# A change to a kernel

A Trainium2 kernel in raw Bass. Each change is traced through the code before it is run; then its result is given, and at the end why.

## The inputs

From the reference program:

~~~python
kernel_name = 'mk_adaln_ffn_d2_seqx_r4_0c89f5'
~~~

The reference program's inputs, by name, type and shape:

~~~text
x: float32 [4, 512, 512]
fside_BxSxS_0: float32 [4, 512, 512]
cond_512: float32 [4, 128]
L0_cond_w: float32 [512]
L0_cond_u: float32 [512]
L0_ffn_gate_w: float32 [8, 512]
L0_ffn_router_bias: float32 [8]
L0_ffn_W1: float32 [8, 512, 352]
L0_ffn_W3: float32 [8, 512, 352]
L0_ffn_W2: float32 [8, 352, 512]
L0_ffn_sw1: float32 [704, 512]
L0_ffn_sw3: float32 [704, 512]
L0_ffn_sw2: float32 [512, 704]
L1_cond_w: float32 [512]
L1_cond_u: float32 [512]
L1_ffn_gate_w: float32 [14, 512]
L1_ffn_cls_w: float32 [14, 512]
L1_ffn_extra_scale: float32 [14]
L1_ffn_extra_bias: float32 [14]
L1_ffn_wg: float32 [14, 352, 512]
L1_ffn_wu: float32 [14, 352, 512]
L1_ffn_wd: float32 [14, 512, 352]
L1_ffn_sg: float32 [704, 512]
L1_ffn_su: float32 [704, 512]
L1_ffn_sd: float32 [512, 704]
~~~

## The kernel

This version passes the check below. Parts that the changes do not touch are left out, as marked.

~~~python
from contextlib import ExitStack
import numpy as np
import concourse.bass as bass
from concourse import mybir
P = 128
B, T, D = 4, 512, 512
N = B * T
NT = N // P
C = D // P
F = 352
FC = -(-F // P)
EXPERTS = (8, 14)
K = 2
SLOTS = tuple((N * K + (P - 1) * e) // P for e in EXPERTS)
UP = C * 2 * F
WC = UP + FC * D
PIECES = ((0, UP // 2), (UP // 2, UP), (UP, WC))
NP, UPP = len(PIECES), 2
UP_PIECES, DOWN_PIECES = range(UPP), range(UPP, NP)
EM, SM = max(EXPERTS), max(SLOTS)
LAYERS = len(EXPERTS)
NW = LAYERS * B * C
AHEAD_X = 4
SLOT_UNITS = (SLOTS[0] - 3) // 4
SLOT_ROUNDS = SLOT_UNITS // 2
LATE = NW // 2 - SLOT_UNITS
HALVES = 2 * NT
assert SLOT_UNITS % 2
E30 = float(np.float32(np.exp(np.float32(30.0))))
def build(nc, x, kt, cond, wdec, ub, gates, bias, scale1, wts, out):
    f32, i32, f32r = mybir.dt.float32, mybir.dt.int32, mybir.dt.float32r
    ALU, ACT, AX = mybir.AluOpType, mybir.ActivationFunctionType, mybir.AxisListType
    ds = bass.ds
    ctx = ExitStack()
    with ctx:
        def sb(name, shape, dt=f32):
            return ctx.enter_context(nc.sbuf_tensor(name, shape, dt))
        def ps(name):
            return ctx.enter_context(nc.psum_tensor(name, [P, 512], f32))
        def sem(name):
            return ctx.enter_context(nc.semaphore(name))
        base_d = nc.dram_tensor("base_d", [N + P, D], f32, kind="Internal").ap()
        x1_d = nc.dram_tensor("x1_d", [N + P, D], f32, kind="Internal").ap()
        acc_d = (x1_d, out)
        xacc_raw = sb("xacc_raw", [P, NT * D + WC])
        xacc = xacc_raw[:, 0:NT * D].rearrange("p (t d) -> p t d", t=NT)
# ... lines 47 to 52 left out
        before = sb("before", [P, P])
# ... lines 54 to 61 left out
        gTl = sb("gTl", [P, FC * P], f32r)
        yb = [sb(f"yb{i}", [P, D]) for i in range(2)]
        btok = yb
        kb = [sb(f"kb{i}", [P, T]) for i in range(2)]
        ek = [sb(f"ek{i}", [P, T]) for i in range(2)]
        euk = [sb(f"euk{i}", [P, T]) for i in range(2)]
        ekv, eukv = sb("ekv", [P, T]), sb("eukv", [P, T])
# ... lines 69 to 83 left out
        iota_s = sb("iota_s", [P, SM])
        seg = sb("seg", [P, EM, NT])
        rA, rB, rC, rD = sb("rA", [P, D]), fwd, rec, bTs
# ... lines 87 to 101 left out
        def in_slot(l):
            n = SLOTS[l]
            return flat_ratio[:, K * NT * P:K * NT * (P + 2 * n)].rearrange("p (k a s) -> p k a s", k=K * NT, a=2)
        slot_w = sb("slot_w", [P, SM])
        slot_f = sb("slot_f", [P, 2, SM])
        slot_i = sb("slot_i", [P, SM], i32)
        CHANGED, ORD, UPCODE, DOWNCODE, OTHER, BUF = range(6)
        BUF1 = 1024
        tab = sb("tab", [P, 5, SM], i32)
        tabf = sb("tabf", [P, 6, SM])
        chosen = sb("chosen", [P, EM + 3], i32)
        h1 = [ps(f"h1_{i}") for i in range(2)]
        h3 = [ps(f"h3_{i}") for i in range(2)]
        XT, GT, Y, LG = ps("XT"), ps("GT"), ps("Y"), ps("LG")
# ... lines 116 to 125 left out
        down_hi = [sem(f"down_hi{l}") for l in range(LAYERS)]
        down_lo = [sem(f"down_lo{l}") for l in range(LAYERS)]
        xs_in = [sem(f"xs_in{i}") for i in range(AHEAD_X)]
        y_out = sem("y_out")
        raw_landed = sem("raw_landed")
        acc_out = sem("acc_out")
        k_in = [sem(f"k_in{i}") for i in range(2)]
        base_out = [sem(f"base_out{i}") for i in range(2)]
# ... lines 134 to 140 left out
        y_copied = sem("y_copied")
# ... lines 142 to 155 left out
        act_on, pool_on, pe_on = sem("act_on"), sem("pool_on"), sem("pe_on")
        U = [0, 2 * NT + SLOTS[0]]
        X = [0, 2 * NT + SLOTS[0]]
        V = [0, NT + SLOTS[0]]
        W = [0, 3 * NP]
        def static_buffer(m):
            return WC if m // NP % 3 == 1 else 0
        finish_in = {t: 2 * t - 3 for t in range(2, NT - 2)} | {NT - 2: HALVES - 8, NT - 1: HALVES - 8}
        split_in = {t: 2 * t - 3 for t in range(2, NT)}
# ... lines 165 to 174 left out
        FOUR, SIX = ((1, 2), (3, 4), (5,), (6, 7)), ((1,), (2,), (3,), (4,), (5,), (6, 7))
# ... lines 176 to 185 left out
        def turn_parts(l, h, point):
            return points[l].get((h, point), (0, ()))
        block = ctx.enter_context(nc.Block())
        @block.sync
        def _(sp):
            def load_w(l, e, p, loaded):
                lo, hi = PIECES[p]
                sp.dma_start(raw[:, lo:hi], wts[l][ds(e, 1), :, lo:hi].rearrange("e p n -> (e p) n")).then_inc(loaded[p], 16)
            def load_x(l, t):
                sp.dma_start(xacc[:, t, :], (x, x1_d)[l][t * P:(t + 1) * P, :]).then_inc(xacc_in[t], 16)
            def store_base(l, t, q):
                sp.wait_ge(xT_sb, q + (2 * NT * l + 1))
                sp.dma_start(base_d[t * P:(t + 1) * P, :], btok[t % 2][:, :]).then_inc(base_out[t % 2], 16)
            def store_acc(l, t):
                sp.wait_ge(y_added, NT * l + t + 2)
                sp.dma_start(acc_d[l][t * P:(t + 1) * P, :], xacc[:, t, :]).then_inc(acc_out, 16)
            def load_ahead(l, s, pieces):
                changed = sp.value_load(tab[0:1, CHANGED, ds(s, 1)])
                with sp.If(changed > 0):
                    o = sp.value_load(tab[0:1, ORD, ds(s, 1)], min_val=0, max_val=EM - 1)
                    e = sp.value_load(chosen[0:1, ds(o + 3, 1)], min_val=0, max_val=EXPERTS[l] - 1)
                    at = sp.value_load(tab[0:1, OTHER, ds(s, 1)], min_val=0, max_val=WC)
                    for p in pieces:
                        lo, hi = PIECES[p]
                        if p < UPP:
                            sp.wait_ge(up_lo[l], o * UPP + (p + 2))
                        else:
                            sp.wait_ge(down_lo[l], o + 2)
                        sp.wait_ge(ex_in[l][p], o * 16 + 32)
                        sp.dma_start(xacc_raw[:, ds(at + (RAW1 + lo), hi - lo)],
                                     wts[l][ds(e, 1), :, lo:hi].rearrange("e p n -> (e p) n")).then_inc(ex_in[l][p], 16)
            for l in range(LAYERS):
                E, NS = EXPERTS[l], SLOTS[l]
# ... lines 219 to 230 left out
                else:
                    o = sp.value_load(tab[0:1, ORD, SLOTS[0] - 1:SLOTS[0]], min_val=0, max_val=EM - 1)
                    for p in range(NP):
                        sp.wait_ge(ex_in[0][p], o * 16 + 48)
                        load_w(l, E, p, dw_in)
                    sp.wait_ge(acc_out, 16 * NT)
                    sp.wait_ge(y_out, 16 * SLOTS[0])
                    for t in range(4):
                        load_x(l, t)
                for p in range(NP):
                    sp.wait_ge(dw_lo, W[l] + p + 1)
                    load_w(l, E + 1, p, dw_in)
                for t in range(4, NT):
                    load_x(l, t)
                if l == 0:
                    sp.wait_ge(consts, 1)
# ... lines 247 to 265 left out
                third = sp.value_load(chosen[0:1, 2:3], min_val=0, max_val=E - 1)
                sp.wait_ge(acc_out, 16 * NT * (l + 1))
                for p in range(NP):
                    lo, hi = PIECES[p]
                    sp.wait_ge(ex_in[l][p], 16)
                    sp.dma_start(xacc_raw[:, RAW1 + lo:RAW1 + hi],
                                 wts[l][ds(third, 1), :, lo:hi].rearrange("e p n -> (e p) n")).then_inc(ex_in[l][p], 16)
                load_ahead(l, 0, UP_PIECES)
                load_ahead(l, 1, UP_PIECES)
                with sp.Fori(0, NS - 2) as s:
                    load_ahead(l, s + 2, UP_PIECES)
                    load_ahead(l, s, DOWN_PIECES)
                for s in range(NS - 2, NS):
                    load_ahead(l, s, DOWN_PIECES)
            sp.wait_ge(y_out, 16 * (SLOTS[0] + SLOTS[1]))
            sp.wait_ge(acc_out, 16 * NT * LAYERS)
            sp.wait_ge(spare_zero, 48)
        @block.gpsimd
        def _(pool):
            for n in range(2):
                pool.dma_start(kb[n][:, :], kt[n, :, :]).then_inc(k_in[n], 16)
            nc.gpsimd.memset(zrow[:, :], 0.0).then_inc(consts, 1)
            nc.gpsimd.memset(ones[:, :], 1.0).then_inc(consts, 1)
            nc.gpsimd.memset(ident[:, :], 0.0).then_inc(consts, 1)
            pool.wait_ge(consts, 3)
            nc.gpsimd.affine_select(out=ident[:, :], in_=ident[:, :], compare_op=ALU.not_equal, fill=1.0, base=0,
                                    pattern=[[-1, P]], channel_multiplier=1).then_inc(consts, 1)
            nc.gpsimd.affine_select(out=before[:, :], in_=ones[:, :], compare_op=ALU.is_gt, fill=0.0, base=0,
                                    pattern=[[1, P]], channel_multiplier=-1).then_inc(consts, 1)
            def iota(dst, pattern, base=0, by_row=0):
                nc.gpsimd.iota(dst, pattern, base=base, channel_multiplier=by_row,
                               allow_small_or_imprecise_dtypes=True).then_inc(consts, 1)
            iota(iota_e[:, :], [[1, EM]])
            iota(rows_j[:, :], [[P, NT]])
# ... lines 300 to 304 left out
            def clamp(n, par):
                pool.wait_ge(exp_k, n + 1)
                pool.sem_inc(pool_on, 1)
                nc.gpsimd.tensor_scalar(ek[par][:, :], ek[par][:, :], E30, None, ALU.min).then_inc(min_k, 1)
                pool.wait_ge(exp_u, n + 1)
                pool.sem_inc(pool_on, 1)
                nc.gpsimd.tensor_scalar(euk[par][:, :], euk[par][:, :], E30, None, ALU.min).then_inc(min_u, 1)
            def products(n, par, load=True):
                pool.wait_ge(min_k, n + 1)
                if not (isinstance(n, int) and n == 0):
                    pool.wait_ge(wkv, n)
                nc.gpsimd.tensor_tensor(ekv[:, :], ek[par][:, :], kb[par][:, :], ALU.mult).then_inc(kv, 1)
                pool.wait_ge(min_u, n + 1)
                nc.gpsimd.tensor_tensor(eukv[:, :], euk[par][:, :], kb[par][:, :], ALU.mult).then_inc(ukv, 1)
                if load:
                    pool.wait_ge(ukv, n + 1)
                    pool.wait_ge(kv, n + 1)
                    pool.dma_start(kb[par][:, :], kt[ds(n + 2, 1), :, :].rearrange("n p t -> (n p) t")).then_inc(k_in[par], 16)
            def add_den(n, par):
                pool.wait_ge(min_u, n + 1)
                pool.wait_ge(den_sum, n + 1)
                nc.gpsimd.tensor_tensor(rec[:, :], rec[:, :], euk[par][:, :], ALU.add).then_inc(den, 1)
            def add_num(n):
                pool.wait_ge(num_sum, n + 1)
                pool.wait_ge(ukv, n + 1)
                nc.gpsimd.tensor_tensor(fwd[:, :], fwd[:, :], eukv[:, :], ALU.add).then_inc(num, 1)
            def gather(l, s):
                if s < AHEAD_X:
                    pool.wait_ge(slots_known, l + 1)
                    pool.wait_ge(x_lo, V[l] + NT)
                    pool.wait_ge(xT_ps, X[l] + 2 * NT)
                    for par in range(2):
                        pool.wait_ge(base_out[par], 16 * (NT // 2) * (l + 1))
                else:
                    pool.wait_ge(xT_ps, X[l] + 2 * NT + s - AHEAD_X + 1)
                if l == 0 and s == 0:
                    pool.wait_ge(spare_zero, 48)
                nc.gpsimd.indirect_dma_start(xs[s % AHEAD_X], None, base_d[:, :],
                                             bass.IndirectOffsetOnAxis(ap=slot_i[:, s:s + 1], axis=0)).then_inc(xs_in[s % AHEAD_X], 16)
            def add_rows(l, s):
                pool.wait_ge(y_copied, l * SLOTS[0] + s + 1)
                if s == 0:
                    pool.wait_ge(acc_out, 16 * NT * (l + 1))
                if l or s:
                    pool.wait_ge(y_out, 16 * (l * SLOTS[0] + s))
                nc.gpsimd.indirect_dma_start(acc_d[l][:, :], bass.IndirectOffsetOnAxis(ap=slot_i[:, s:s + 1], axis=0),
                                             yb[s % 2][:, :], None, compute_op=ALU.add).then_inc(y_out, 16)
            clamp(0, 0)
            for n in range(NW // 2):
                products(n, n % 2)
# ... lines 355 to 357 left out
            for l in range(LAYERS):
                NS = SLOTS[l]
# ... lines 360 to 384 left out
            for p in range(NP):
                pool.wait_ge(ex_in[LAYERS - 1][p], o * 16 + 48)
                pool.sem_inc(raw_landed, 1)
        @block.scalar
        def _(act):
            def exps(n, par):
                act.wait_ge(k_in[par], 16 * (n // 2 + 1) if isinstance(n, int) else n * 8 + (16 - 8 * par))
                if not (isinstance(n, int) and n < 2):
                    act.wait_ge(wkv, n - 1)
                nc.scalar.activation(ek[par][:, :], kb[par][:, :], ACT.Exp).then_inc(exp_k, 1)
                nc.scalar.activation(euk[par][:, :], kb[par][:, :], ACT.Exp, bias=ul[:, ds(n, 1)]).then_inc(exp_u, 1)
            def part(l, kind, t):
                q = use_of[kind, t]
                if kind == "x":
                    act.wait_ge(xT_ps, q + (X[l] + 1))
                    if t >= 4:
                        act.wait_ge(x_lo, t + (V[l] - 3))
                    nc.scalar.activation(bT[t % 4], XT[:, :], ACT.Tanh, scale=0.5).then_inc(xT_sb, 1)
                else:
                    act.wait_ge(xT_ps, q + (X[l] + 1))
                    par = t % 2
                    if t >= 2:
                        act.wait_ge(base_out[par], 16 * (l * NT // 2 + t // 2))
                    elif l:
                        act.wait_ge(y_out, 16 * SLOTS[0])
                    nc.scalar.activation(btok[par][:, :], XT[:, :], ACT.Copy).then_inc(xT_sb, 1)
            def split_tile(l, t):
                act.wait_ge(bT_sb, t + (NT * l + 1))
                if t >= 2:
                    act.wait_ge(h3_ps, t * 2 + (U[l] - 2))
                elif l:
                    act.wait_ge(h3_ps, U[l])
                nc.scalar.activation(xTh[t % 2][:, :], bT[t % 4], ACT.Copy).then_inc(x_hi, 1)
            def silu(u, par):
                act.wait_ge(h1_ps, u + 1)
                nc.scalar.activation(g[par][:, 0:F], h1[par][:, 0:F], ACT.Silu).then_inc(silu_sb, 1)
            def split_g(u):
                act.wait_ge(gT_ps, u + 1)
                nc.scalar.activation(gTh[:, :], GT[:, 0:FC * P], ACT.Copy).then_inc(gT_hi, 1)
            def split_slot(l, s, par):
                act.wait_ge(xT_ps, s + (X[l] + 2 * NT + 1))
                if isinstance(s, int) and s == 0:
                    act.wait_ge(h3_ps, U[l] + 2 * NT - 2)
                else:
                    act.wait_ge(h3_ps, s + (U[l] + 2 * NT - 1))
                nc.scalar.activation(xTh[par][:, :], XT[:, :], ACT.Copy).then_inc(x_hi, 1)
            def copy_y(l, s, par, first=False):
                act.wait_ge(unit_done, U[l] + 2 * NT + s + 1)
                if first:
                    act.wait_ge(base_out[par], 16 * (NT // 2) * (l + 1))
                    act.wait_ge(slots_known, l + 1)
                else:
                    act.wait_ge(y_out, 16 * l * SLOTS[0] + 16 * (s - 1))
                nc.scalar.activation(yb[par][:, :], Y[:, :], ACT.Copy, scale=slot_w[:, ds(s, 1)]).then_inc(y_copied, 1)
            def static_hi(m):
                p, (lo, hi), at = m % NP, PIECES[m % NP], static_buffer(m)
                act.wait_ge(dw_in[p], 16 * (m // NP + 1))
                nc.scalar.activation(w_hi[:, at + lo:at + hi], raw[:, lo:hi], ACT.Copy).then_inc(dw_hi, 1)
            def changed(s):
                return act.value_load(tab[0:1, CHANGED, ds(s, 1)])
            def split_w(l, s, pieces, is_changed):
                with act.If(is_changed > 0):
                    o = act.value_load(tab[0:1, ORD, ds(s, 1)], min_val=0, max_val=EM - 1)
                    at = act.value_load(tab[0:1, OTHER, ds(s, 1)], min_val=0, max_val=WC)
                    for p in pieces:
                        lo, hi = PIECES[p]
                        act.wait_ge(ex_in[l][p], o * 16 + 16)
                        act.sem_inc(act_on, 1)
                        nc.scalar.activation(w_hi[:, ds(at + lo, hi - lo)], xacc_raw[:, ds(at + (RAW1 + lo), hi - lo)],
                                             ACT.Copy).then_inc(up_hi[l] if p < UPP else down_hi[l], 1)
            act.wait_ge(wkv_p_in, 48)
            nc.scalar.activation(wl[:, :, :], wl[:, :, :], ACT.Exp).then_inc(astep, 1)
            act.wait_ge(astep, 1)
            nc.scalar.activation(wl[:, :, :], wl[:, :, :], ACT.Exp, scale=-1.0).then_inc(astep, 1)
            act.wait_ge(step, 1)
            nc.scalar.activation(tf[:, :], tf[:, :], ACT.Tanh, scale=0.5).then_inc(astep, 1)
            for n in range(2):
                exps(n, n)
            for l in range(LAYERS):
                NS = SLOTS[l]
# ... lines 465 to 504 left out
                def route(l):
                    n = NT * EXPERTS[l]
                    act.wait_ge(rt_dve, 3 * l + 1)
                    if l == 0:
                        nc.scalar.activation(rB[:, 0:n], rA[:, 0:n], ACT.Tanh, scale=0.5).then_inc(rt_act, 1)
                    else:
                        nc.scalar.activation(rB[:, 0:n].rearrange("p (t e) -> p t e", t=NT),
                                             rA[:, 0:2 * n].rearrange("p (t e) -> p t e", t=NT)[:, :, EM:], ACT.Tanh, scale=0.5).then_inc(rt_act, 1)
                        act.wait_ge(rt_dve, 6)
                        nc.scalar.activation(rB[:, 0:n], rB[:, 0:n], ACT.Exp).then_inc(rt_act, 1)
                for h in range(HALVES):
                    turn(h)
# ... lines 517 to 523 left out
                for m in range(2 * NP + UPP, 3 * NP):
                    static_hi(W[l] + m)
                u0 = U[l] + 2 * NT
                def slot(s, par, silu_of=True, x_of=True, first=False):
                    here = changed(s)
                    if silu_of:
                        ahead = changed(s + 2)
                    split_g(s + u0)
                    if silu_of:
                        split_w(l, s + 2, UP_PIECES, ahead)
                    split_w(l, s, DOWN_PIECES, here)
                    if x_of:
                        split_slot(l, s + 3, 1 - par)
                    if silu_of:
                        silu(s + (u0 + 2), par)
                    copy_y(l, s, par, first)
                def slot_of(s, first=False):
                    slot(s, s % 2, s + 2 < NS, s + 3 < NS, first)
                for s in range(2):
                    split_slot(l, s, s)
                silu(u0, 0)
# ... lines 545 to 548 left out
                for s in range(2):
                    slot_of(s, first=True)
                if l == 0:
                    with act.Fori(0, SLOT_ROUNDS) as i:
                        for k in range(8):
                            slot(i * 8 + (2 + k), k % 2)
                            if k % 4 == 0:
                                exps(i * 2 + (NW // 2 + 1 + k // 4), (k // 4 + 1) % 2)
                    for s in range(2 + 8 * SLOT_ROUNDS, NS):
                        slot_of(s)
                        if s == 2 + 8 * SLOT_ROUNDS:
                            exps(NW // 2 + SLOT_UNITS, 1)
                else:
                    rounds = (NS - 5) // 2
                    with act.Fori(0, rounds) as i:
                        for k in range(2):
                            slot(i * 2 + (2 + k), k)
                    for s in range(2 + 2 * rounds, NS):
                        slot_of(s)
        @block.vector
        def _(dve):
            done = {"n": 0}
            def link(ins):
                done["n"] += 1
                ins.then_inc(step, 1)
                dve.wait_ge(step, done["at"] + done["n"])
            done["at"] = 0
            def enter(i, per_round):
                done["base"], done["outer"], done["n"] = done["n"], done["at"], 0
                done["at"] = i * per_round + done["base"]
            def leave(rounds, per_round):
                assert done["n"] == per_round, done["n"]
                done["at"], done["n"] = done["outer"], done["base"] + rounds * per_round
            flat_dec = dec[:, :, :, :].rearrange("p l b c -> p (l b c)")
            flat_osc = osc[:, :, :, :].rearrange("p l b c -> p (l b c)")
            WKV_LINKS = 5
            def wkv_part(n, par, q, part):
                dec_n, osc_n = flat_dec[:, ds(n, 1)], flat_osc[:, ds(n, 1)]
                if part in (1, 3):
                    src = ek[par] if part == 1 else ekv
                    if part == 1:
                        if not (isinstance(n, int) and n == 0):
                            dve.wait_ge(wkv, n)
                        dve.wait_ge(min_k, n + 1)
                    else:
                        dve.wait_ge(den_sum, n + 1)
                        dve.wait_ge(kv, n + 1)
                    nc.vector.tensor_tensor_scan(fwd[:, :], dec_n.to_broadcast([P, T]), src[:, :], 0.0, ALU.mult, ALU.add)
                    link(nc.vector.tensor_tensor_scan(bwd[:, 0:T][:, ::-1], dec_n.to_broadcast([P, T]),
                                                      src[:, ::-1], 0.0, ALU.mult, ALU.add))
                elif part == 2:
                    nc.vector.scalar_tensor_tensor(rec[:, :], bwd[:, 1:T + 1], dec_n, fwd[:, :], ALU.mult, ALU.add).then_inc(den_sum, 1)
                elif part == 4:
                    nc.vector.scalar_tensor_tensor(fwd[:, :], bwd[:, 1:T + 1], dec_n, fwd[:, :], ALU.mult, ALU.add).then_inc(num_sum, 1)
                elif part in (5, 6):
                    if part == 5:
                        dve.wait_ge(den, n + 1)
                        link(nc.vector.tensor_scalar(rec[:, :], rec[:, :], 1e-8, None, ALU.max))
                    half = slice((part - 5) * T // 2, (part - 4) * T // 2)
                    link(nc.vector.reciprocal(rec[:, half], rec[:, half]))
                else:
                    dve.wait_ge(num, n + 1)
                    nc.vector.scalar_tensor_tensor(flat_ratio[:, ds(q * T, T)], fwd[:, :], osc_n, rec[:, :],
                                                   ALU.mult, ALU.mult).then_inc(wkv, 1)
            def finish(l, t):
                b, j = t // 4, t % 4
                dve.wait_ge(xT_sb, use_of["x", t] + (2 * NT * l + 1))
                dve.wait_ge(wkv, l * NW // 2 + b * C + C)
                nc.vector.scalar_tensor_tensor(bT[j].rearrange("p (c t) -> p c t", c=C), bT[j].rearrange("p (c t) -> p c t", c=C), 1.0,
                                               ratio[:, ds(b, 1), :, j * P:(j + 1) * P].rearrange("p a c t -> p (a c) t"),
                                               ALU.add, ALU.mult).then_inc(bT_sb, 1)
            def split_tile(l, t):
                dve.wait_ge(x_hi, t + (V[l] + 1))
                nc.vector.tensor_tensor(xTl[t % 2][:, :], bT[t % 4], xTh[t % 2][:, :].bitcast(f32), ALU.subtract).then_inc(x_lo, 1)
            def split_slot(l, s, par):
                dve.wait_ge(x_hi, s + (V[l] + NT + 1))
                nc.vector.tensor_tensor(xTl[par][:, :], XT[:, :], xTh[par][:, :].bitcast(f32), ALU.subtract).then_inc(x_lo, 1)
            def split_g(u):
                dve.wait_ge(gT_hi, u + 1)
                nc.vector.tensor_tensor(gTl[:, :], GT[:, 0:FC * P], gTh[:, :].bitcast(f32), ALU.subtract).then_inc(gT_lo, 1)
            def static_lo(m):
                p, (lo, hi), at = m % NP, PIECES[m % NP], static_buffer(m)
                dve.wait_ge(dw_hi, m + 1)
                nc.vector.tensor_tensor(w_lo[:, at + lo:at + hi], raw[:, lo:hi],
                                        w_hi[:, at + lo:at + hi].bitcast(f32), ALU.subtract).then_inc(dw_lo, 1)
            def changed(s):
                return dve.value_load(tab[0:1, CHANGED, ds(s, 1)])
            def split_w(l, s, pieces, is_changed):
                with dve.If(is_changed > 0):
                    o = dve.value_load(tab[0:1, ORD, ds(s, 1)], min_val=0, max_val=EM - 1)
                    at = dve.value_load(tab[0:1, OTHER, ds(s, 1)], min_val=0, max_val=WC)
                    for p in pieces:
                        lo, hi = PIECES[p]
                        if p < UPP:
                            dve.wait_ge(up_hi[l], o * UPP + (p + 1))
                        else:
                            dve.wait_ge(down_hi[l], o + 1)
                        nc.vector.tensor_tensor(w_lo[:, ds(at + lo, hi - lo)], xacc_raw[:, ds(at + (RAW1 + lo), hi - lo)],
                                                w_hi[:, ds(at + lo, hi - lo)].bitcast(f32),
                                                ALU.subtract).then_inc(up_lo[l] if p < UPP else down_lo[l], 1)
            def gate(u, par):
                dve.wait_ge(silu_sb, u + 1)
                dve.wait_ge(h3_ps, u + 1)
                nc.vector.tensor_tensor(g[par][:, 0:F], g[par][:, 0:F], h3[par][:, 0:F], ALU.mult).then_inc(g_sb, 1)
            def add_shared(l, t):
                dve.wait_ge(unit_done, U[l] + 2 * t + 2)
                dve.wait_ge(xacc_in[t], 16 * (l + 1))
                nc.vector.tensor_tensor(xacc[:, t, :], xacc[:, t, :], Y[:, :], ALU.add).then_inc(y_added, 1)
# ... lines 657 to 659 left out
            def route_scores(l):
                E = EXPERTS[l]
# ... lines 662 to 670 left out
                else:
# ... lines 672 to 677 left out
                    link(nc.vector.tensor_reduce(m16[0][:, :], b3, AX.X, ALU.max))
                    nc.vector.tensor_tensor(b3, b3, wide(1, m16[0]), ALU.subtract).then_inc(rt_dve, 2)
                    dve.wait_ge(rt_act, 3)
                    link(nc.vector.tensor_reduce(m16[0][:, :], b3, AX.X, ALU.add))
# ... lines 682 to 708 left out
            def place_tables(l):
                E, NS = EXPERTS[l], SLOTS[l]
                over = lambda a, n: a[:, 0:E].rearrange("p (a e) -> p a e", a=1).to_broadcast([P, n, E])
                by_slot = lambda n: iota_s[:, 0:n].rearrange("p (s a) -> p s a", a=1).to_broadcast([P, n, E])
                counts, ntiles, ends, filled = cnt
                dve.wait_ge(rt_pe, 2 * l + 1)
                link(nc.vector.tensor_copy(et(l, rA), LG[:, 256:256 + NT * E].rearrange("p (t e) -> p e t", t=NT)))
                link(nc.vector.tensor_tensor_scan(rC[:, 0:NT * E], seg[:, :, :].rearrange("p e t -> p (e t)")[:, 0:NT * E],
                                                  rA[:, 0:NT * E], 0.0, ALU.mult, ALU.add))
                link(nc.vector.tensor_copy(counts[:, 0:E], et(l, rC)[:, :, NT - 1]))
                link(nc.vector.tensor_tensor(et(l, rB), counts[:, 0:E].rearrange("p (e a) -> p e a", a=1).to_broadcast([P, E, NT]),
                                             rows_j[:, :].rearrange("p (a t) -> p a t", a=1).to_broadcast([P, E, NT]), ALU.is_gt))
                link(nc.vector.tensor_reduce(ntiles[:, 0:E], et(l, rB), AX.X, ALU.add))
                link(nc.vector.tensor_tensor_scan(ends[:, 0:E], ones[:, 0:E], ntiles[:, 0:E], 0.0, ALU.mult, ALU.add))
                link(nc.vector.tensor_scalar(counts[:, 0:E], ntiles[:, 0:E], 1.0, None, ALU.min))
                link(nc.vector.tensor_tensor_scan(filled[:, 0:E], ones[:, 0:E], counts[:, 0:E], 0.0, ALU.mult, ALU.add))
                NO = EM + 3
                ro = rD[:, 0:NO * E].rearrange("p (s e) -> p s e", s=NO)
                link(nc.vector.tensor_tensor(ro, by_slot(NO), over(filled, NO), ALU.is_gt))
                link(nc.vector.tensor_reduce(rB[:, 0:NO], ro, AX.X, ALU.add))
                nc.vector.tensor_scalar(chosen[:, :], rB[:, 0:NO], float(E - 1), None, ALU.min)
                rs = rD[:, 0:NS * E].rearrange("p (s e) -> p s e", s=NS)
                link(nc.vector.tensor_tensor(rs, by_slot(NS), over(ends, NS), ALU.is_gt))
                link(nc.vector.tensor_tensor(rs, rs, over(counts, NS), ALU.mult))
                link(nc.vector.tensor_reduce(rB[:, 0:NS], rs, AX.X, ALU.add))
                link(nc.vector.tensor_scalar(filled[:, E - 1:E], filled[:, E - 1:E], -1.0, None, ALU.add))
                order, changed = tabf[:, ORD, 0:NS], tabf[:, CHANGED, 0:NS]
                link(nc.vector.tensor_scalar(order, rB[:, 0:NS], filled[:, E - 1:E], None, ALU.min))
                nc.vector.memset(tabf[:, CHANGED, 0:1], 0.0)
                link(nc.vector.tensor_tensor(tabf[:, CHANGED, 1:NS], tabf[:, ORD, 1:NS], tabf[:, ORD, 0:NS - 1], ALU.subtract))
                link(nc.vector.tensor_scalar(rB[:, 0:NS], changed, -2.0, 1.0, ALU.mult, ALU.add))
                link(nc.vector.tensor_tensor_scan(tabf[:, BUF, 0:NS], rB[:, 0:NS], changed, 0.0, ALU.mult, ALU.add))
                nc.vector.tensor_scalar(tabf[:, OTHER, 0:NS], tabf[:, BUF, 0:NS], -float(WC), float(WC), ALU.mult, ALU.add)
                link(nc.vector.tensor_scalar(rB[:, 0:NS], iota_s[:, 0:NS], ends[:, E - 1:E], None, ALU.is_le))
                nc.vector.tensor_scalar(tabf[:, DOWNCODE, 0:NS], order, float(NP - UPP), 1.0, ALU.mult, ALU.add)
                link(nc.vector.tensor_scalar(tabf[:, UPCODE, 0:NS], order, float(UPP), 1.0, ALU.mult, ALU.add))
                for r in (UPCODE, DOWNCODE):
                    link(nc.vector.scalar_tensor_tensor(tabf[:, r, 0:NS], tabf[:, BUF, 0:NS], float(BUF1), tabf[:, r, 0:NS], ALU.mult, ALU.add))
                    link(nc.vector.tensor_tensor(tabf[:, r, 0:NS], tabf[:, r, 0:NS], rB[:, 0:NS], ALU.mult))
                link(nc.vector.memset(tabf[:, CHANGED, 0:1], 1.0))
                nc.vector.tensor_copy(tab[:, :, 0:NS], tabf[:, 0:BUF, 0:NS]).then_inc(routed, 1)
                link(nc.vector.tensor_tensor(ntiles[:, 0:E], ends[:, 0:E], ntiles[:, 0:E], ALU.subtract))
            def place_tokens(l):
                E = EXPERTS[l]
                swap = lambda a: a[:, 0:NT * E].rearrange("p (e t) -> p t e", e=E)
                over = lambda a, n: a[:, 0:E].rearrange("p (a e) -> p a e", a=1).to_broadcast([P, n, E])
                counts, ntiles, ends, filled = cnt
                b3, c3 = te(l, rB), te(l, rC)
                link(nc.vector.tensor_tensor(et(l, rC), et(l, rC), et(l, rA), ALU.subtract))
                link(nc.vector.tensor_tensor(b3, swap(rC), LG[:, 0:NT * E].rearrange("p (t e) -> p t e", t=NT), ALU.add))
                link(nc.vector.scalar_tensor_tensor(b3, over(ntiles, NT), float(P), b3, ALU.mult, ALU.add))
                for j in range(K):
                    link(nc.vector.tensor_tensor(c3, te(l, oh[j]), b3, ALU.mult))
                    link(nc.vector.tensor_reduce(pos2[:, j * NT:(j + 1) * NT], c3, AX.X, ALU.add))
                link(nc.vector.tensor_copy(pos_i[:, :], pos2[:, :]))
                link(nc.vector.tensor_scalar(pos_i[:, :], pos_i[:, :], 7, None, ALU.logical_shift_right))
                link(nc.vector.tensor_copy(slot_s[:, :], pos_i[:, :]))
                link(nc.vector.scalar_tensor_tensor(row_q[:, :], slot_s[:, :], -float(P), pos2[:, :], ALU.mult, ALU.add))
            def each(a, n):
                return a[:, :].rearrange("p (k a) -> p k a", a=1).to_broadcast([P, K * NT, n])
            def mark_rows(l):
                link(nc.vector.tensor_tensor(in_row, iota_q[:, :].rearrange("p (a q) -> p a q", a=1).to_broadcast([P, K * NT, P]),
                                             each(row_q, P), ALU.is_equal))
            def mark_slots(l):
                NS = SLOTS[l]
                by_token, by_weight = in_slot(l)[:, :, 0, :], in_slot(l)[:, :, 1, :]
                link(nc.vector.scalar_tensor_tensor(by_token, iota_s[:, 0:NS].rearrange("p (a s) -> p a s", a=1).to_broadcast([P, K * NT, NS]),
                                                    -1.0, each(slot_s, NS), ALU.add, ALU.is_equal))
                link(nc.vector.tensor_tensor(by_weight, by_token, each(wsel2, NS), ALU.mult))
                nc.vector.tensor_tensor(by_token, by_token, each(token1[:, :, :].rearrange("p k t -> p (k t)"), NS),
                                        ALU.mult).then_inc(rt_dve, 1)
            def know_slots(l):
                NS = SLOTS[l]
                dve.wait_ge(rt_pe, 2 * l + 2)
                spare, token = slot_f[:, 0, 0:NS], slot_f[:, 1, 0:NS]
                nc.vector.tensor_copy(slot_w[:, 0:NS], LG[:, NS:2 * NS])
                nc.vector.tensor_scalar(spare, LG[:, 0:NS], 0.0, None, ALU.is_equal)
                link(nc.vector.tensor_scalar(token, LG[:, 0:NS], -1.0, None, ALU.add))
                link(nc.vector.scalar_tensor_tensor(token, spare, spare1[:, :], token, ALU.mult, ALU.add))
                nc.vector.tensor_copy(slot_i[:, 0:NS], token).then_inc(slots_known, 1)
# ... lines 789 to 813 left out
            for l in range(LAYERS):
                NS = SLOTS[l]
# ... lines 816 to 828 left out
                def wkv_point(h, point):
                    n, some = turn_parts(l, h, point)
                    for i in some:
                        wkv_part(n, n % 2, n - l * NW // 2, i)
# ... lines 833 to 876 left out
                def slot(s, par, n=None, q=None, w_par=0, mid=(), end=(), gate_of=True, up_of=True, x_of=True):
                    here = changed(s)
                    if up_of:
                        ahead = changed(s + 2)
                    if gate_of:
                        gate(s + (u0 + 1), 1 - par)
                    for part in mid:
                        wkv_part(n, w_par, q, part)
                    split_g(s + u0)
                    if up_of:
                        split_w(l, s + 2, UP_PIECES, ahead)
                    split_w(l, s, DOWN_PIECES, here)
                    if x_of:
                        split_slot(l, s + 3, 1 - par)
                    for part in end:
                        wkv_part(n, w_par, q, part)
                def slot_of(s, n=None, q=None, w_par=0, **parts):
                    slot(s, s % 2, n, q, w_par, gate_of=s + 1 < NS, up_of=s + 2 < NS, x_of=s + 3 < NS, **parts)
                for s in range(2):
# ... lines 896 to 919 left out
        def _(pe):
# ... lines 921 to 940 left out
            def up(par, xpar, buf):
                for ps_, off, s in ((h1, 0, h1_ps), (h3, F, h3_ps)):
                    for c in range(C):
                        at = buf * WC + c * 2 * F + off
                        hi, lo = (a[xpar][:, c * P:(c + 1) * P] for a in (xTh, xTl))
                        nc.tensor.matmul(ps_[par][:, 0:F], hi, w_hi[:, at:at + F], start=(c == 0), stop=False)
                        nc.tensor.matmul(ps_[par][:, 0:F], hi, w_lo[:, at:at + F], start=False, stop=False)
                        last = nc.tensor.matmul(ps_[par][:, 0:F], lo, w_hi[:, at:at + F], start=False, stop=(c == C - 1))
                    last.then_inc(s, 1)
            def transpose_g(u, par):
                pe.wait_ge(g_sb, u + 1)
                for j in range(FC):
                    last = nc.tensor.transpose(GT[:, j * P:(j + 1) * P], g[par][:, j * P:(j + 1) * P], ident[:, :])
                last.then_inc(gT_ps, 1)
            def down(u, buf, first, last_of):
                at = lambda j: buf * WC + UP + j * D
                for j in range(FC):
                    hi = gTh[:, j * P:(j + 1) * P]
                    nc.tensor.matmul(Y[:, :], hi, w_hi[:, at(j):at(j) + D], start=(first and j == 0), stop=False)
                    nc.tensor.matmul(Y[:, :], hi, w_lo[:, at(j):at(j) + D], start=False, stop=False)
                pe.wait_ge(gT_lo, u + 1)
                for j in range(FC):
                    last = nc.tensor.matmul(Y[:, :], gTl[:, j * P:(j + 1) * P], w_hi[:, at(j):at(j) + D],
                                            start=False, stop=(last_of and j == FC - 1))
                last.then_inc(unit_done, 1)
            def transpose_slot(l, s, at):
                pe.wait_ge(xs_in[at], (s - at) * (16 // AHEAD_X) + (16 + 16 * l * len(range(at, SLOTS[0], AHEAD_X))))
                if isinstance(s, int) and s == 0:
                    pe.wait_ge(xT_sb, 2 * NT * (l + 1))
                else:
                    pe.wait_ge(x_lo, s + (V[l] + NT))
                for c in range(C):
                    last = nc.tensor.transpose(XT[:, c * P:(c + 1) * P], xs[at][:, c * P:(c + 1) * P], ident[:, :])
                last.then_inc(xT_ps, 1)
            pe.wait_ge(consts, 12)
            pe.wait_ge(params_in, 80)
            for l in range(LAYERS):
                NS = SLOTS[l]
# ... lines 979 to 983 left out
                def weights(n):
                    pe.wait_ge(dw_lo, W[l] + n)
                def shared_up(h):
                    if h % 2 == 0:
                        pe.wait_ge(x_lo, h // 2 + (V[l] + 1))
                    up(h % 2, h // 2 % 2, h % 2)
                def turn(h):
# ... lines 991 to 1004 left out
                    if h % 2 == 0:
                        if l and h == 0:
                            pe.wait_ge(y_copied, SLOTS[0])
                        pe.wait_ge(y_added, h // 2 + (NT * l + 1))
                    weights(2 * NP)
# ... lines 1010 to 1020 left out
                def load(row, s):
                    return pe.value_load(tab[0:1, row, ds(s, 1)])
                def slot_up(s, par, code):
                    pe.wait_ge(x_lo, s + (V[l] + NT + 1))
                    pe.sem_inc(pe_on, 1)
                    with pe.If(code > BUF1):
                        pe.wait_ge(up_lo[l], code & (BUF1 - 1))
                        pe.sem_inc(pe_on, 1)
                        up(par, par, 1)
                    with pe.Else():
                        with pe.If(code > 0):
                            pe.wait_ge(up_lo[l], code & (BUF1 - 1))
                            pe.sem_inc(pe_on, 1)
                            up(par, par, 0)
                        with pe.Else():
                            pe.wait_ge(h3_ps, s + u0)
                            pe.sem_inc(h1_ps, 1)
                            pe.sem_inc(h3_ps, 1)
                def slot(s, k, up_of=True, x_of=True, first=False):
                    par = k % 2
                    code = load(DOWNCODE, s)
                    if up_of:
                        ahead_code = load(UPCODE, s + 2)
                    transpose_g(s + u0, par)
                    if up_of:
                        slot_up(s + 2, par, ahead_code)
                    if x_of:
                        transpose_slot(l, s + 3, (k + 3) % AHEAD_X)
                    if first:
                        pe.wait_ge(y_added, NT * (l + 1) + 1)
                    else:
                        pe.wait_ge(y_copied, s + SLOTS[0] * l)
                    pe.wait_ge(gT_hi, s + (u0 + 1))
                    with pe.If(code > BUF1):
                        pe.wait_ge(down_lo[l], code & (BUF1 - 1))
                        pe.sem_inc(pe_on, 1)
                        down(s + u0, 1, True, True)
                    with pe.Else():
                        with pe.If(code > 0):
                            pe.wait_ge(down_lo[l], code & (BUF1 - 1))
                            pe.sem_inc(pe_on, 1)
                            down(s + u0, 0, True, True)
                        with pe.Else():
                            pe.wait_ge(gT_lo, s + (u0 + 1))
                            pe.sem_inc(unit_done, 1)
                def slot_of(s, first=False):
                    slot(s, s, s + 2 < NS, s + 3 < NS, first)
                for s in range(2):
# ... lines 1069 to 1083 left out
def pack_experts(up, gate, down):
    e = up.shape[0]
    both = np.concatenate([gate, up], axis=2).reshape(e, C, P, 2 * F).transpose(0, 2, 1, 3).reshape(e, P, UP)
    padded = np.zeros((e, FC * P, D), np.float32)
    padded[:, :F] = down
    low = padded.reshape(e, FC, P, D).transpose(0, 2, 1, 3).reshape(e, P, FC * D)
    return np.ascontiguousarray(np.concatenate([both, low], axis=2))
def kernel(x, fside_BxSxS_0, cond_512, L0_cond_w, L0_cond_u, L0_ffn_gate_w, L0_ffn_router_bias, L0_ffn_W1,
# ... lines 1092 to 1098 left out
    rep = lambda v, n: np.ascontiguousarray(np.broadcast_to(np.tile(a(v), n), (P, n * a(v).size)))
# ... lines 1100 to 1123 left out
    ap = {n: nc.dram_tensor(f"in_{n}", v.shape, mybir.dt.float32, kind="ExternalInput").ap() for n, v in ins.items()}
    out = nc.dram_tensor("out_x", (N + P, D), mybir.dt.float32, kind="ExternalOutput").ap()
# ... lines 1126 to 1130 left out
~~~

## The check

Each version is built for the chip and then run in the instruction-level simulator with its race detector on. The run must end, and the outputs must be finite and agree with the reference within bounds. A version can fail by a data race, a semaphore race, a deadlock, NaN or inf, wrong values, a read of memory that it has not written, or a refusal by the build. The simulator fills memory that was never written with NaN and refuses most reads of bytes that still belong to an earlier tile.

## Change 1, to the kernel above

~~~diff
--- before.py
+++ after.py
@@ -21,6 +21,7 @@
 LAYERS = len(EXPERTS)
 NW = LAYERS * B * C
 AHEAD_X = 4
+YB = 4
 SLOT_UNITS = (SLOTS[0] - 3) // 4
 SLOT_ROUNDS = SLOT_UNITS // 2
 LATE = NW // 2 - SLOT_UNITS
@@ -62,6 +63,7 @@
         gTl = sb("gTl", [P, FC * P], f32r)
         yb = [sb(f"yb{i}", [P, D]) for i in range(2)]
         btok = yb
+        ys = [yb[0][:, :], yb[1][:, :], xacc[:, 5, :], xacc[:, 6, :]]
         kb = [sb(f"kb{i}", [P, T]) for i in range(2)]
         ek = [sb(f"ek{i}", [P, T]) for i in range(2)]
         euk = [sb(f"euk{i}", [P, T]) for i in range(2)]
@@ -102,6 +104,7 @@
         def in_slot(l):
             n = SLOTS[l]
             return flat_ratio[:, K * NT * P:K * NT * (P + 2 * n)].rearrange("p (k a s) -> p k a s", k=K * NT, a=2)
+        unused = sb("unused", [P, 1])
         slot_w = sb("slot_w", [P, SM])
         slot_f = sb("slot_f", [P, 2, SM])
         slot_i = sb("slot_i", [P, SM], i32)
@@ -348,7 +351,7 @@
                 if l or s:
                     pool.wait_ge(y_out, 16 * (l * SLOTS[0] + s))
                 nc.gpsimd.indirect_dma_start(acc_d[l][:, :], bass.IndirectOffsetOnAxis(ap=slot_i[:, s:s + 1], axis=0),
-                                             yb[s % 2][:, :], None, compute_op=ALU.add).then_inc(y_out, 16)
+                                             ys[s % YB], None, compute_op=ALU.add).then_inc(y_out, 16)
             clamp(0, 0)
             for n in range(NW // 2):
                 products(n, n % 2)
@@ -428,14 +431,17 @@
                 else:
                     act.wait_ge(h3_ps, s + (U[l] + 2 * NT - 1))
                 nc.scalar.activation(xTh[par][:, :], XT[:, :], ACT.Copy).then_inc(x_hi, 1)
-            def copy_y(l, s, par, first=False):
+            def copy_y(l, s, at, first=False):
                 act.wait_ge(unit_done, U[l] + 2 * NT + s + 1)
                 if first:
-                    act.wait_ge(base_out[par], 16 * (NT // 2) * (l + 1))
+                    if at < 2:
+                        act.wait_ge(base_out[at], 16 * (NT // 2) * (l + 1))
+                    else:
+                        act.wait_ge(acc_out, 16 * NT * (l + 1))
                     act.wait_ge(slots_known, l + 1)
                 else:
-                    act.wait_ge(y_out, 16 * l * SLOTS[0] + 16 * (s - 1))
-                nc.scalar.activation(yb[par][:, :], Y[:, :], ACT.Copy, scale=slot_w[:, ds(s, 1)]).then_inc(y_copied, 1)
+                    act.wait_ge(y_out, s * 16 + 16 * (l * SLOTS[0] - YB + 1))
+                nc.scalar.activation(ys[at], Y[:, :], ACT.Copy, scale=slot_w[:, ds(s, 1)]).then_inc(y_copied, 1)
             def static_hi(m):
                 p, (lo, hi), at = m % NP, PIECES[m % NP], static_buffer(m)
                 act.wait_ge(dw_in[p], 16 * (m // NP + 1))
@@ -524,21 +530,22 @@
                 for m in range(2 * NP + UPP, 3 * NP):
                     static_hi(W[l] + m)
                 u0 = U[l] + 2 * NT
-                def slot(s, par, silu_of=True, x_of=True, first=False):
+                def slot(s, k, silu_of=True, x_of=True, first=False):
+                    par = k % 2
                     here = changed(s)
                     if silu_of:
                         ahead = changed(s + 2)
                     split_g(s + u0)
+                    if x_of:
+                        split_slot(l, s + 3, 1 - par)
                     if silu_of:
                         split_w(l, s + 2, UP_PIECES, ahead)
                     split_w(l, s, DOWN_PIECES, here)
-                    if x_of:
-                        split_slot(l, s + 3, 1 - par)
                     if silu_of:
                         silu(s + (u0 + 2), par)
-                    copy_y(l, s, par, first)
+                    copy_y(l, s, k % YB, first)
                 def slot_of(s, first=False):
-                    slot(s, s % 2, s + 2 < NS, s + 3 < NS, first)
+                    slot(s, s, s + 2 < NS, s + 3 < NS, first)
                 for s in range(2):
                     split_slot(l, s, s)
                 silu(u0, 0)
@@ -549,9 +556,13 @@
                 for s in range(2):
                     slot_of(s, first=True)
                 if l == 0:
-                    with act.Fori(0, SLOT_ROUNDS) as i:
+                    for s in range(2, 2 + 8):
+                        slot_of(s, first=s < YB)
+                        if s % 4 == 2:
+                            exps(NW // 2 + 1 + s // 4, (s // 4 + 1) % 2)
+                    with act.Fori(1, SLOT_ROUNDS) as i:
                         for k in range(8):
-                            slot(i * 8 + (2 + k), k % 2)
+                            slot(i * 8 + (2 + k), 2 + k)
                             if k % 4 == 0:
                                 exps(i * 2 + (NW // 2 + 1 + k // 4), (k // 4 + 1) % 2)
                     for s in range(2 + 8 * SLOT_ROUNDS, NS):
@@ -559,11 +570,13 @@
                         if s == 2 + 8 * SLOT_ROUNDS:
                             exps(NW // 2 + SLOT_UNITS, 1)
                 else:
-                    rounds = (NS - 5) // 2
-                    with act.Fori(0, rounds) as i:
-                        for k in range(2):
-                            slot(i * 2 + (2 + k), k)
-                    for s in range(2 + 2 * rounds, NS):
+                    for s in range(2, 2 + YB):
+                        slot_of(s, first=s < YB)
+                    rounds = (NS - 5) // YB
+                    with act.Fori(1, rounds) as i:
+                        for k in range(YB):
+                            slot(i * YB + (2 + k), 2 + k)
+                    for s in range(2 + YB * rounds, NS):
                         slot_of(s)
         @block.vector
         def _(dve):
@@ -709,7 +722,7 @@
             def place_tables(l):
                 E, NS = EXPERTS[l], SLOTS[l]
                 over = lambda a, n: a[:, 0:E].rearrange("p (a e) -> p a e", a=1).to_broadcast([P, n, E])
-                by_slot = lambda n: iota_s[:, 0:n].rearrange("p (s a) -> p s a", a=1).to_broadcast([P, n, E])
+                each_e = lambda a, n: a[:, 0:n].rearrange("p (s a) -> p s a", a=1).to_broadcast([P, n, E])
                 counts, ntiles, ends, filled = cnt
                 dve.wait_ge(rt_pe, 2 * l + 1)
                 link(nc.vector.tensor_copy(et(l, rA), LG[:, 256:256 + NT * E].rearrange("p (t e) -> p e t", t=NT)))
@@ -724,11 +737,14 @@
                 link(nc.vector.tensor_tensor_scan(filled[:, 0:E], ones[:, 0:E], counts[:, 0:E], 0.0, ALU.mult, ALU.add))
                 NO = EM + 3
                 ro = rD[:, 0:NO * E].rearrange("p (s e) -> p s e", s=NO)
-                link(nc.vector.tensor_tensor(ro, by_slot(NO), over(filled, NO), ALU.is_gt))
+                link(nc.vector.tensor_tensor(ro, each_e(iota_s, NO), over(filled, NO), ALU.is_gt))
                 link(nc.vector.tensor_reduce(rB[:, 0:NO], ro, AX.X, ALU.add))
                 nc.vector.tensor_scalar(chosen[:, :], rB[:, 0:NO], float(E - 1), None, ALU.min)
                 rs = rD[:, 0:NS * E].rearrange("p (s e) -> p s e", s=NS)
-                link(nc.vector.tensor_tensor(rs, by_slot(NS), over(ends, NS), ALU.is_gt))
+                at = tabf[:, DOWNCODE, 0:NS]
+                link(nc.vector.tensor_scalar(unused[:, :], ends[:, E - 1:E], -1.0, float(NS), ALU.mult, ALU.add))
+                link(nc.vector.tensor_scalar(at, iota_s[:, 0:NS], unused[:, :], None, ALU.subtract))
+                link(nc.vector.tensor_tensor(rs, each_e(at, NS), over(ends, NS), ALU.is_gt))
                 link(nc.vector.tensor_tensor(rs, rs, over(counts, NS), ALU.mult))
                 link(nc.vector.tensor_reduce(rB[:, 0:NS], rs, AX.X, ALU.add))
                 link(nc.vector.tensor_scalar(filled[:, E - 1:E], filled[:, E - 1:E], -1.0, None, ALU.add))
@@ -739,7 +755,7 @@
                 link(nc.vector.tensor_scalar(rB[:, 0:NS], changed, -2.0, 1.0, ALU.mult, ALU.add))
                 link(nc.vector.tensor_tensor_scan(tabf[:, BUF, 0:NS], rB[:, 0:NS], changed, 0.0, ALU.mult, ALU.add))
                 nc.vector.tensor_scalar(tabf[:, OTHER, 0:NS], tabf[:, BUF, 0:NS], -float(WC), float(WC), ALU.mult, ALU.add)
-                link(nc.vector.tensor_scalar(rB[:, 0:NS], iota_s[:, 0:NS], ends[:, E - 1:E], None, ALU.is_le))
+                link(nc.vector.tensor_scalar(rB[:, 0:NS], at, 0.0, None, ALU.is_gt))
                 nc.vector.tensor_scalar(tabf[:, DOWNCODE, 0:NS], order, float(NP - UPP), 1.0, ALU.mult, ALU.add)
                 link(nc.vector.tensor_scalar(tabf[:, UPCODE, 0:NS], order, float(UPP), 1.0, ALU.mult, ALU.add))
                 for r in (UPCODE, DOWNCODE):
@@ -748,6 +764,7 @@
                 link(nc.vector.memset(tabf[:, CHANGED, 0:1], 1.0))
                 nc.vector.tensor_copy(tab[:, :, 0:NS], tabf[:, 0:BUF, 0:NS]).then_inc(routed, 1)
                 link(nc.vector.tensor_tensor(ntiles[:, 0:E], ends[:, 0:E], ntiles[:, 0:E], ALU.subtract))
+                link(nc.vector.tensor_scalar(ntiles[:, 0:E], ntiles[:, 0:E], unused[:, :], None, ALU.add))
             def place_tokens(l):
                 E = EXPERTS[l]
                 swap = lambda a: a[:, 0:NT * E].rearrange("p (e t) -> p t e", e=E)
@@ -883,11 +900,11 @@
                     for part in mid:
                         wkv_part(n, w_par, q, part)
                     split_g(s + u0)
+                    if x_of:
+                        split_slot(l, s + 3, 1 - par)
                     if up_of:
                         split_w(l, s + 2, UP_PIECES, ahead)
                     split_w(l, s, DOWN_PIECES, here)
-                    if x_of:
-                        split_slot(l, s + 3, 1 - par)
                     for part in end:
                         wkv_part(n, w_par, q, part)
                 def slot_of(s, n=None, q=None, w_par=0, **parts):
@@ -1042,10 +1059,10 @@
                     if up_of:
                         ahead_code = load(UPCODE, s + 2)
                     transpose_g(s + u0, par)
+                    if x_of:
+                        transpose_slot(l, s + 3, (k + 3) % AHEAD_X)
                     if up_of:
                         slot_up(s + 2, par, ahead_code)
-                    if x_of:
-                        transpose_slot(l, s + 3, (k + 3) % AHEAD_X)
                     if first:
                         pe.wait_ge(y_added, NT * (l + 1) + 1)
                     else:
~~~

### Trace

1. Hunks in order.
 - `YB = 4` is added.
 - `ys` lists `yb[0]`, `yb[1]`, `xacc[:, 5, :]` and `xacc[:, 6, :]`.
 - `unused` is a new [P, 1] fp32 tensor.
 - `add_rows` reads `ys[s % YB]` as its scatter source.
 - `copy_y` takes `at`, writes `ys[at]`, waits `acc_out` for a first use with `at >= 2`, and for a use that is not the first waits `y_out` at four slots' distance.
 - ACT `slot` moves `split_slot` ahead of both `split_w`; its loops peel one round and start at 1.
 - `place_tables` computes `unused` and `at` (in row `DOWNCODE` of `tabf`), so idle slots come first; `ntiles` is shifted by `unused`.
 - DVE moves `split_slot` ahead of `split_w`; PE moves `transpose_slot` ahead of `slot_up`.

2. Sizes. SLOTS = (39, 45), WC = 4352, SLOT_UNITS = 9, SLOT_ROUNDS = 4. `xacc_raw` has 8192 + 4352 = 12544 columns. Tiles 5 and 6 cover columns 2560 to 3583. Do the raw weight buffers overlap them? Accesses reach RAW1 + 2·WC, so RAW1 is at most 3840. The definition is left out; if the buffers fill the tensor to its end, RAW1 = 3840 and tile 6 ends 256 columns below it.

3. Writers of tiles 5 and 6 before the first `copy_y` into them. `store_acc` reads the tile and increments `acc_out` by 16. `act.wait_ge(acc_out, 16 * NT * (l + 1))` asks 256, then 512, which are full totals of all stores issued so far, so out-of-order DMA completion does no harm. `add_shared` is ordered before each store by `y_added`. After layer 0, `load_x(1, t)` is behind `sp.wait_ge(y_out, 16 * SLOTS[0])`, on the same SP stream for t up to 15; every scatter has finished reading.

4. Does the ACT wait on `acc_out` close a cycle? SP itself waits for that value before loading the third expert, and the stores need only the shared units. No printed store waits on the `copy_y` of a slot of its own layer.

5. Reuse distance. For s = 4, layer 0: `s * 16 + 16 * (0 - 4 + 1)` = 16, so scatter 0, the reader of `ys[0]`, is done. For s = 38: 560 = 35 scatters, the last being slot 34, the previous user of `ys[2]`. In layer 1, s = 4 gives 16·(39 + 1). Scatters are serial because `add_rows` waits for the previous `y_out`, so the count names exactly those.

6. ACT loops. Layer 0: 0, 1, then 2..9 peeled, `Fori(1, 4)` covers 10..33, tail 34..38. `slot(i * 8 + (2 + k), 2 + k)` gives s % 4 = (2 + k) % 4. Peeled `exps`: s = 2 gives n = 17, par 1; s = 6 gives n = 18, par 0, the former round 0. Integer waits are 16·9 = 144 and 160; the register form gives 17·8 + 8 = 144 and 18·8 + 16 = 160. Layer 1: 2..5, rounds = 10, loop 6..41, tail 42..44; s = 41 prefetches 43 and 44. The pool's s indexes a Python list, so it is static and its `s % YB` agrees.

7. The reorder, iteration s. PE `transpose_slot(s + 3)` waits `x_lo` for slots through s + 2, the last readers of XT; DVE gives that in iteration s - 1 (for s = 0 in the prologue, as the old `slot_up(2)` already needed it there). ACT `split_slot(s + 3)` waits `h3_ps` for u0 + s + 2, meaning slot s + 1's up, which PE did in iteration s - 1. Neither needs `slot_up(s + 2)` or `split_w(s + 2)`. From slot 4 on, Pool's gather itself waits only for older transposes; its further waits for the first four slots (`slots_known`, `x_lo`, `base_out`, `spare_zero`) are on work ahead of the slots. No cycle arises.

8. Does `split_w(s + 2, UP_PIECES)` still wait for the buffer's last reader? Slot s + 1's up precedes `transpose_g(s)` on PE, and ACT's `split_g(s)` waits `gT_ps`. The Trainium skill's tensor-engine page states that MATMULs start and complete in program order, so those reads are over. DOWN pieces: `down(s - 1)` also precedes `transpose_g(s)`.

9. Tables. `iota_s` is 1-based, as `mark_slots` adds -1. `unused` = NS - ends[E-1], nonnegative since NS bounds the tile total. `at` = iota - unused. Idle slots have `at <= 0`, so none exceeds `ends`, even an end of 0; ORD is 0 and the code is multiplied by 0. Real slots get the old numbers shifted. `ntiles` gains `unused`, so token positions move by the same number of slots. `tabf[:, DOWNCODE]` is overwritten only after the linked `is_gt` read. New read-after-write pairs are separated by `link`, which waits on `step`; an unwaited pair would be unsafe by the skill's vector page. The pointer scalar is a [P, 1] fp32 SBUF operand, legal for VectorE.

10. Idle slots first: CHANGED[0] is still 1 and BUF 0, so the first expert change is handled at slot 0 as before. The last slot's ORD is still filled - 1, so `o * 16 + 48` stands.

11. Skipped up at slot 0: PE waits `h3_ps >= u0`, then increments. `silu` reads h1 left by shared units, finite. A sequencer increment does not by itself show that an engine transpose has ended: could `silu(u0)` overwrite g[0] while unit 30's transpose reads it? In steady state `split_g(s)` precedes `silu(s + 2)` on ACT and waits `gT_ps`. At the prologue the ACT lines are left out (turn), so this is not settled there; no printed line shows a fault.

12. Skipped down at slot 0: PE first waits `y_added` at NT·(l + 1) + 1, then `gT_lo`, then increments `unit_done`. ACT's Y read is therefore apart from DVE's. Y holds the shared result, and `slot_w` is 0 for empty columns, so zeros go to the spare rows through `spare1`. The gather reads spare rows behind `spare_zero`.

13. Small matters: `unused` adds 4 bytes per partition and a total cannot be formed. New links are counted by `done`; `place_tables` holds no enter/leave. The ACT write and DMA read of `xacc[:, 5, :]` are plain SBUF rows.

14. Weighing: no fault follows from the printed lines. The riskiest new access is ACT's write into tiles 5 and 6, closed by the `acc_out` wait and by SP's `y_out` wait before reloading. Remaining risk lies in the unseen prologue with idle slots in front. A pass is forecast.

Verdict before the run: it passes the check (chance of passing: 83 in 100).

### Result

The version passed the check. It also gave the right result on a Trainium2 chip.

## Why change 1 passed

A near version failed with a data race:

~~~text
RaceCondition: Single-core race (core 0)
READ(x1_d) without proper synchronization with prior op WRITE(x1_d) that updates y_out2 to 144, but this READ only waited on y_out2 >= 128. Both are SDMA packets (numbered per (queue, engine) ring, over the whole run, in the order their producers registered them): prior is packet #100 on SWDGE queue 0 (qPoolDynamic) engine 8; current is packet #101 on SWDGE queue 0 (qPoolDynamic) engine 8: same ring (engine 8), but no packet from #100 up to (not including) #101 carries DMB, and a bit on the later packet itself orders nothing before it. Remedy: DMB on the earlier packet (or one between them) if [cut]
[cut]
~~~

From that version to this one (the hunks that bear on the fault; 11 others are left out):

~~~diff
--- before.py
+++ after.py
@@ -131,5 +130,5 @@
         down_lo = [sem(f"down_lo{l}") for l in range(LAYERS)]
         xs_in = [sem(f"xs_in{i}") for i in range(AHEAD_X)]
-        y_out = [sem(f"y_out{i}") for i in range(YB)]
+        y_out = sem("y_out")
         raw_landed = sem("raw_landed")
         acc_out = sem("acc_out")
@@ -163,7 +162,4 @@
         V = [0, NT + SLOTS[0]]
         W = [0, 3 * NP]
-        def added(l, at, s=None):
-            done = sum(len(range(at, SLOTS[i], YB)) for i in range(l))
-            return 16 * (done + (0 if s is None else len(range(at, s, YB))))
         def static_buffer(m):
             return WC if m // NP % 3 == 1 else 0
@@ -356,18 +346,11 @@
                                              bass.IndirectOffsetOnAxis(ap=slot_i[:, s:s + 1], axis=0)).then_inc(xs_in[s % AHEAD_X], 16)
             def add_rows(l, s):
+                pool.wait_ge(y_copied, l * SLOTS[0] + s + 1)
                 if s == 0:
                     pool.wait_ge(acc_out, 16 * NT * (l + 1))
-                if s >= 2 * YB:
-                    is_first = pool.value_load(tab[0:1, CHANGED, s:s + 1], min_val=0, max_val=1)
-                pool.wait_ge(y_copied, l * SLOTS[0] + s + 1)
-                for at in range(YB):
-                    if at == s % YB or s < 2 * YB:
-                        if added(l, at, s):
-                            pool.wait_ge(y_out[at], added(l, at, s))
-                    else:
-                        pool.wait_ge(y_out[at], is_first * 16 + (added(l, at, s) - 16))
-                pool.sem_inc(pool_on, 1)
+                if l or s:
+                    pool.wait_ge(y_out, 16 * (l * SLOTS[0] + s))
                 nc.gpsimd.indirect_dma_start(acc_d[l][:, :], bass.IndirectOffsetOnAxis(ap=slot_i[:, s:s + 1], axis=0),
-                                             ys[s % YB], None, compute_op=ALU.add).then_inc(y_out[s % YB], 16)
+                                             ys[s % YB], None, compute_op=ALU.add).then_inc(y_out, 16)
             clamp(0, 0)
             for n in range(NW // 2):
~~~

The place most easily broken is `add_rows`. Each scatter accumulates into `acc_d[l]`, and different slots can name the same rows: a token has K = 2 slots, and empty columns all go to spare rows. `pool.wait_ge(y_out, 16 * (l * SLOTS[0] + s))` on one semaphore demands every earlier scatter in full, so slot 34 is awaited by 16 · 35 = 560 before slot 35 is issued.

The near version had four semaphores and, from s = 8, waited on the other three with `is_first * 16 + (added(l, at, s) - 16)`. With CHANGED 0 this leaves the newest scatter of each unwaited. 144 is the ninth on `y_out2`, slot 34; 128 is that count less 16, which slots 35, 36 and 37 would each use. The packet numbers narrow it to one: #101 comes directly after #100 on the ring, so the reader is slot 35's scatter. Likely these are idle or partly filled slots sharing spare rows: CHANGED is 0 there, and before change 1 idle slots came last; the near version's own order is not printed.

The rule: an accumulating DMA must wait for an earlier DMA that writes the same bytes, and one ring does not order them. The Trainium skill's DMA page says both; the message says the second, for packets with no DMB on the earlier one or between them. Placing idle slots first does not itself remove shared spare rows; the serial wait makes the sharing harmless. The near version on a chip: not run.

The trace in hindsight. The forecast was right. Step 5 decided it: "Scatters are serial because `add_rows` waits for the previous `y_out`", which closes both source reuse and the overlapping accumulates, though the trace used it only for reuse. Step 12 sent zeros to the spare rows without testing two scatters on them, and step 14 ranked the ACT write into tiles 5 and 6 higher. Steps 2 (RAW1), 7 and 11 (the prologue) rest on left-out lines; the pass and the right chip result show no failure from the `g[0]` doubt or from the assumed weight buffer bounds.

To carry over. When scatter-adds may name the same rows, padding rows included, check that each waits for the full completion of every earlier scatter that can overlap it. More source buffers do not loosen that wait, and sharing a ring does not replace it.
